# A change to a kernel

A Trainium2 kernel in raw Bass. Each change is traced through the code before it is run; then its result is given, and at the end why.

## The inputs

From the reference program:

~~~python
kernel_name = 'mk_hybrid_d4_jaxref_r8_7088c0'
~~~

The reference program's inputs, by name, type and shape:

~~~text
L0_attn_a_x: float32 [4, 512, 128]
L0_attn_a_c_attn_w: float32 [384, 128]
L0_attn_a_c_attn_b: float32 [384]
L0_attn_a_q2l_w: float32 [32, 8]
L0_attn_a_q2l_b: float32 [32]
L0_attn_a_kv2l_w: float32 [32, 8]
L0_attn_a_kv2l_b: float32 [32]
L0_attn_a_l2o_w: float32 [8, 32]
L0_attn_a_l2o_b: float32 [8]
L0_attn_a_wqk_w: float32 [32, 32]
L0_attn_a_wqk_b: float32 [32]
L0_attn_a_cproj_w: float32 [128, 128]
L0_attn_a_cproj_b: float32 [128]
L0_attn_b_w_qkv: float32 [384, 128]
L0_attn_b_w_fc: float32 [128, 128]
L0_attn_b_b_fc: float32 [128]
L0_attn_b_gamma: float32 [128]
L0_attn_b_beta: float32 [128]
L0_ffn_Wg: float32 [128, 8]
L0_ffn_W1: float32 [8, 128, 176]
L0_ffn_W2: float32 [8, 128, 176]
L0_ffn_W3: float32 [8, 176, 128]
L0_ffn_Ws1: float32 [128, 352]
L0_ffn_Ws2: float32 [128, 352]
L0_ffn_Ws3: float32 [352, 128]
L1_attn_a_norm_w: float32 [128]
L1_attn_a_a: float32 [16, 64, 64]
L1_attn_a_b: float32 [16, 8, 64]
L1_attn_a_c: float32 [16, 64, 8]
L1_attn_a_skip: float32 [16, 8]
L1_attn_a_w_out: float32 [128, 128]
L1_attn_a_b_out: float32 [128]
L1_attn_b_Wqkv: float32 [384, 128]
L1_attn_b_bqkv: float32 [384]
L1_attn_b_Wproj: float32 [128, 128]
L1_attn_b_bproj: float32 [128]
L1_attn_b_scale: float32 []
L1_ffn_router_weight: float32 [16, 128]
L1_ffn_e_bias: float32 [16]
L1_ffn_gate_w: float32 [16, 64, 128]
L1_ffn_up_w: float32 [16, 64, 128]
L1_ffn_down_w: float32 [16, 128, 64]
L1_ffn_sh_gate_w: float32 [128, 128]
L1_ffn_sh_up_w: float32 [128, 128]
L1_ffn_sh_down_w: float32 [128, 128]
L2_attn_a_in_proj_w: float32 [512, 128]
L2_attn_a_conv_w: float32 [256, 4]
L2_attn_a_conv_b: float32 [256]
L2_attn_a_x_proj_w: float32 [96, 256]
L2_attn_a_dt_proj_w: float32 [256, 64]
L2_attn_a_dt_proj_b: float32 [256]
L2_attn_a_A_log: float32 [256, 16]
L2_attn_a_D: float32 [256]
L2_attn_a_out_proj_w: float32 [128, 256]
L2_attn_b_in_proj_w: float32 [512, 128]
L2_attn_b_conv_w: float32 [256, 4]
L2_attn_b_conv_b: float32 [256]
L2_attn_b_x1_proj_w: float32 [40, 256]
L2_attn_b_dt1_proj_w: float32 [256, 8]
L2_attn_b_dt1_proj_b: float32 [256]
L2_attn_b_A1_log: float32 [256, 16]
L2_attn_b_D1: float32 [256]
L2_attn_b_x2_proj_w: float32 [40, 256]
L2_attn_b_dt2_proj_w: float32 [256, 8]
L2_attn_b_dt2_proj_b: float32 [256]
L2_attn_b_A2_log: float32 [256, 16]
L2_attn_b_D2: float32 [256]
L2_attn_b_out_proj_w: float32 [128, 256]
L2_ffn_w1_w: float32 [512, 128]
L2_ffn_w1_s: float32 [512]
L2_ffn_w2_w: float32 [512, 128]
L2_ffn_w2_s: float32 [512]
L2_ffn_h1_w: float32 [512, 512]
L2_ffn_h1_s: float32 [512]
L2_ffn_h2_w: float32 [512, 512]
L2_ffn_h2_s: float32 [512]
L2_ffn_w3_w: float32 [128, 512]
L2_ffn_w3_s: float32 [128]
L3_attn_a_Wq: float32 [256, 128]
L3_attn_a_Wk: float32 [256, 128]
L3_attn_a_Wv: float32 [256, 128]
L3_attn_a_Wo: float32 [128, 256]
L3_attn_b_Wk: float32 [128, 128]
L3_attn_b_Wv: float32 [128, 128]
L3_attn_b_Wr: float32 [128, 128]
L3_attn_b_Wo: float32 [128, 128]
L3_attn_b_time_decay: float32 [128]
L3_attn_b_time_first: float32 [128]
L3_ffn_phi_w: float32 [2048, 128]
L3_ffn_phi_b: float32 [2048]
L3_ffn_expert_w: float32 [64, 128, 128]
L3_ffn_expert_b: float32 [64, 128]
~~~

## The kernel

This version passes the check below. Parts that the changes do not touch are left out, as marked.

~~~python
from contextlib import ExitStack, contextmanager
import numpy as np
import concourse.bass as bass
from concourse import mybir
F32 = mybir.dt.float32
BF16 = mybir.dt.bfloat16
F16 = mybir.dt.float16
U32 = mybir.dt.uint32
ALU = mybir.AluOpType
ACT = mybir.ActivationFunctionType
AX = mybir.AxisListType
P = 128
BATCH, TIME = 4, 512
TOKENS = BATCH * TIME
CHUNK = 512
CHUNKS = TOKENS // CHUNK
TILES = TOKENS // P
QT = CHUNK // P
MASKED = -1e30
LOWEST = -3e38
HIGHEST = 3e38
# ... lines 22 to 28 left out
def stage(g, semaphores):
# ... lines 30 to 32 left out
    with ExitStack() as ctx:
        def sb(name, shape, dtype=F32):
            return ctx.enter_context(nc.sbuf_tensor(f"{name}_{n}", shape, dtype))
# ... lines 36 to 45 left out
def fixed(tensor, j):
    return tensor[:, j * CHUNK:(j + 1) * CHUNK]
class InnerNorm:
    SEMAPHORES = "n_centred n_squared n_var n_logged n_rstd n_normed"
    def __init__(self, g, sems, centre, var, sq, rstd, arrived=None, raised=None):
        self.g, self.centre, self.var, self.sq, self.rstd, self.arrived, self.raised = g, centre, var, sq, rstd, arrived, raised
        self.centred, self.squared, self.var_ready, self.logged, self.rstd_ready, self.normed = sems
# ... lines 53 to 56 left out
        nc.tensor.matmul(self.centre[c], g.centre, fixed(g.resid, c), start=True, stop=True).then_inc(self.centred, 1)
    def mean_chunk(self, pe, c):
        nc, g = self.g.nc, self.g
        pe.wait_ge(self.squared, c + 1)
# ... lines 61 to 73 stand in the diff
            act.wait_ge(self.centred, c + 1)
            nc.scalar.activation(self.sq[:, c, :], self.centre[c], ACT.Square).then_inc(self.squared, 1)
        def invert(c):
            act.wait_ge(self.var_ready, c + 1)
            nc.scalar.activation(self.rstd[:, c, :], self.var[c % 2], ACT.Ln, bias=g.eps5).then_inc(self.logged, 1)
            act.wait_ge(self.logged, c + 1)
            nc.scalar.activation(self.rstd[:, c, :], self.rstd[:, c, :], ACT.Exp, scale=-0.5).then_inc(self.rstd_ready, 1)
        if first == 0:
            nc.scalar.preload_act_table_set("natural_log_exp_and_others")
        for c in range(first, last):
            if c == first:
                square(c)
            if c + 1 < last:
                square(c + 1)
            invert(c)
    def vector(self, dve, c):
        nc, g = self.g.nc, self.g
        dve.wait_ge(self.rstd_ready, c + 1)
        if self.raised:
            nc.vector.scalar_tensor_tensor(out=fixed(g.normed, c), in0=self.centre[c], scalar=self.raised, in1=self.rstd[:, c, :],
                                           op0=ALU.mult, op1=ALU.mult).then_inc(self.normed, 1)
        else:
            nc.vector.tensor_tensor(fixed(g.normed, c), self.centre[c], self.rstd[:, c, :], ALU.mult).then_inc(self.normed, 1)
def latent_attention(g):
    nc, bank, w = g.nc, g.bank, g.w["l0a"]
    HEADS, HD, LAT, GROUPS, STEP = 16, 8, 32, 4, 4
    ITEMS = STEP * QT
    TURNS = CHUNKS * GROUPS
    RING, VALUES, FIRST = 12, 3, 1
    SCALE = LAT ** -0.5
    PARTS_DMA = 12 * 16
    MAXIMA = slice(96, 96 + 2 * STEP)
    with stage(g, InnerNorm.SEMAPHORES + " table_cast qkv_ready qkv_kept lat_ready turned roped qk_ready x_kept q1_kept k1_kept rest_ready k2_kept q2_kept low_kept "
                  "vlat_ready vl_kept v2_ready v_kept stacked0 stacked1 cleared score_ready max_ready maxt_ready hi_kept m_placed "
                  "st_ready exp_ready weighed logged inv_ready y_kept out_ready resid_done biased bounced_k bounced_q rows_set "
                  "max_twice sums_kept den_ready choice_made trimmed") as (sb, sems):
        (qkv_ready, qkv_kept, lat_ready, turned, roped, qk_ready, x_kept, q1_kept, k1_kept, rest_ready, k2_kept, q2_kept, low_kept,
         vlat_ready, vl_kept, v2_ready, v_kept, stacked0, stacked1, cleared, score_ready, max_ready, maxt_ready, hi_kept, m_placed,
         st_ready, exp_ready, weighed, logged, inv_ready, y_kept, out_ready, resid_done, biased, bounced_k, bounced_q, rows_set,
# ... lines 113 to 139 left out
        norm = InnerNorm(g, sems[:6], bank[2:6], bank[0:2], pt[:, 0:CHUNKS, :], pt[:, CHUNKS:2 * CHUNKS, :], g.x_loaded)
# ... lines 141 to 151 left out
        with nc.Block() as block:
            @block.tensor
            def _(pe):
# ... lines 155 to 164 left out
                def latents(i, m):
# ... lines 166 to 169 left out
                    if i == 0 and m == 1:
                        pe.wait_ge(norm.logged, CHUNKS)
# ... lines 172 to 193 left out
                def values(m):
                    pe.wait_ge(vl_kept, m + 1)
                    for kt in range(QT):
                        mm = nc.tensor.matmul(value_bank(m)[:, kt * LAT:(kt + 1) * LAT], vl[:, kt * P:(kt + 1) * P], w["l2o"],
                                              start=True, stop=True)
                    mm.then_inc(v2_ready, 1)
# ... lines 200 to 330 left out
            def _(act):
# ... lines 332 to 364 left out
                def log_sum(m):
                    act.wait_ge(den_ready, m + 1)
                    after(act, y_kept, m)
                    nc.scalar.activation(inv[:, :], VSUM, ACT.Ln).then_inc(logged, 1)
                def invert(m):
                    act.wait_ge(logged, m + 1)
# ... lines 371 to 415 left out
            def _(pool):
# ... lines 417 to 431 left out
                for q in range(TURNS * QT):
                    kt, first = q % QT, q * STEP % RING
# ... lines 434 to 453 left out
            def _(dve):
# ... lines 455 to 470 left out
                def left(i, m):
# ... lines 472 to 474 left out
                    nc.vector.tensor_tensor(rest[:, i, :], (kr, x)[i][:, :], (kp, qp)[i][:, m % 2, 0, :], ALU.subtract).then_inc(rest_ready, 1)
                def third(i, m):
# ... lines 477 to 479 left out
                    nc.vector.tensor_tensor((kp, qp)[i][:, m % 2, 2, :], rest[:, i, :], (kp, qp)[i][:, m % 2, 1, :],
                                            ALU.subtract).then_inc(low_kept, 1)
# ... lines 482 to 499 left out
                def place_maxima(m):
                    dve.wait_ge(hi_kept, m + 1)
                    nc.vector.scalar_tensor_tensor(out=qs1[MAXIMA, m % GROUPS, :, :],
# ... lines 503 to 505 left out
                                                   op0=ALU.mult, op1=ALU.subtract).then_inc(m_placed, 1)
# ... lines 507 to 573 left out
def chosen(nc, link, sb, name, values, pick, width):
    top = sb(f"{name}_top", [P, TILES, 8])
    rest = sb(f"{name}_rest", [P, TILES, width])
    for t in range(TILES):
        last = nc.vector.max(top[:, t, :], values[:, t, :])
    link(last)
    link(nc.vector.memset(top[:, :, pick:8], HIGHEST))
    for t in range(TILES):
        last = nc.vector.match_replace(rest[:, t, :], top[:, t, :], values[:, t, :], HIGHEST)
    link(last)
    link(nc.vector.tensor_tensor(rest[:], rest[:], values, ALU.not_equal))
    return top, rest
# ... lines 586 to 591 left out
        dve.wait_ge(step, count[0])
    def skip():
        count[0] += 1
    return link, skip
# ... lines 596 to 605 stand in the diff
        act.wait_ge(step, 5)
        nc.scalar.activation(self.e[:], self.e[:], ACT.Exp).then_inc(step, 1)
    def vector(self, nc, dve, step, sb, scores, weights, between):
        link, skip = linked(dve, step, between)
        top, picked = chosen(nc, link, sb, "r_e", scores[:], 2, 8)
        den = sb("r_den", [P, TILES])
        wide = [P, TILES, 8]
        link(nc.vector.tensor_tensor(self.e[:], scores[:], top[:, :, 0:1].broadcast_to(wide), ALU.subtract))
        dve.wait_ge(step, 6)
        skip()
        link(nc.vector.tensor_tensor(picked[:], picked[:], self.e[:], ALU.mult))
        link(nc.vector.tensor_reduce(den[:], picked[:], AX.X, ALU.add))
        link(nc.vector.reciprocal(den[:], den[:]))
        return nc.vector.tensor_tensor(weights, picked[:], den[:].unsqueeze(2).broadcast_to(wide), ALU.mult)
# ... lines 620 to 629 stand in the diff
    def scalar(self, nc, act, step):
        pass
    def vector(self, nc, dve, step, sb, scores, weights, between):
        link, _ = linked(dve, step, between)
        wide = [P, TILES, 16]
        biased = sb("r_biased", wide)
        hi = sb("r_hi", [P, TILES, 4, 2])
        lo = sb("r_lo", [P, TILES, 4, 2])
        best = sb("r_best", [P, TILES, 4])
        next1 = sb("r_next1", [P, TILES, 4])
        next2 = sb("r_next2", [P, TILES, 4])
        group = sb("r_group", [P, TILES, 8])
        total = sb("r_total", [P, TILES])
        tt = nc.vector.tensor_tensor
        link(nc.vector.memset(group[:], LOWEST))
        link(tt(biased[:], scores[:], self.g.w["l1f"]["e_bias"].unsqueeze(1).broadcast_to(wide), ALU.add))
        pairs = biased[:].rearrange("p t (q a) -> p t q a", a=2)
        pair = lambda x: x[:].rearrange("p t q a -> p t (q a)")
        link(tt(pair(hi), pairs[:, :, :, 0], pairs[:, :, :, 1], ALU.max))
        link(tt(pair(lo), pairs[:, :, :, 0], pairs[:, :, :, 1], ALU.min))
        link(tt(best[:], hi[:, :, :, 0], hi[:, :, :, 1], ALU.max))
        link(tt(next1[:], hi[:, :, :, 0], hi[:, :, :, 1], ALU.min))
        link(tt(next2[:], lo[:, :, :, 0], lo[:, :, :, 1], ALU.max))
        link(tt(next1[:], next1[:], next2[:], ALU.max))
        link(tt(group[:, :, 0:4], best[:], next1[:], ALU.add))
        _, g1 = chosen(nc, link, sb, "r_g", group[:], 2, 8)
        quads = lambda x: x[:].rearrange("p t (q a) -> p t q a", a=4)
        link(tt(quads(biased), quads(biased), g1[:, :, 0:4].unsqueeze(3).broadcast_to([P, TILES, 4, 4]),
                ALU.mult))
        _, hot = chosen(nc, link, sb, "r_e", biased[:], 4, 16)
        link(tt(weights, scores[:], hot[:], ALU.mult))
        link(nc.vector.tensor_reduce(total[:], weights, AX.X, ALU.add))
        link(nc.vector.tensor_scalar(total[:], total[:], self.TINY, None, ALU.add))
        link(nc.vector.reciprocal(total[:], total[:]))
        link(nc.vector.tensor_scalar(total[:], total[:], self.SCALE, None, ALU.mult))
# ... lines 665 to 685 stand in the diff
        edges = [k * router.width for k in range(experts) if m * P < k * router.width < (m + 1) * P]
        cut = edges[0] if edges else m * P + P // 2
        return [(0, cut - m * P, m * P // router.width), (cut - m * P, P, cut // router.width)]
    def routed_before(i):
        return i // EACH * ROUTED + max(0, i % EACH - SHARED)
    with stage(g, InnerNorm.SEMAPHORES + " gate_ready up_ready gated product_done weighed down_done resid_done cleared logit_ready "
                  "score_kept step weight_ready turned turn_kept stored found_most x1_kept x_cut most_kept most_turned top_kept most_spread scaled "
                  "scales_ready hi_made raised lo_made " + " ".join(f"spread{k}" for k in range(SLOTS))) as (sb, sems):
        (gate_ready, up_ready, gated, product_done, weighed, down_done, resid_done, cleared, logit_ready, score_kept, step,
         weight_ready, turned, turn_kept, stored, found_most, x1_kept, x_cut, most_kept, most_turned, top_kept, most_spread, scaled,
         scales_ready, hi_made, raised, lo_made) = sems[6:33]
        spread_in = sems[33:]
        wide = nc.dram_tensor(f"f_wide_{g.count}", (CHUNKS, 32, CHUNK), F32).ap()
        gate = sb("f_gate", [P, 2, CHUNK])
        hid = sb("f_hid", [P, RING, CHUNK])
# ... lines 701 to 707 stand in the diff
        scores = sb("r_scores", [P, TILES, experts])
        weights = sb("r_weights", [P, TILES, 32])
        flat = sb("r_flat", [P, CHUNK])
        router.e = sb("r_exp", [P, TILES, 8])
        with nc.Block() as block:
            @block.tensor
# ... lines 714 to 720 stand in the diff
                    if i >= 2:
# ... lines 722 to 733 stand in the diff
                    nc.tensor.matmul(bank[i % 2 * 2], w["gate"][:, m * P:(m + 1) * P], fixed(g.normed, c),
                                     start=True, stop=True).then_inc(gate_ready, 1)
                    if i >= 2:
                        pe.wait_ge(product_done, i - 1)
                    nc.tensor.matmul(bank[i % 2 * 2 + 1], w["up"][:, m * P:(m + 1) * P], fixed(g.normed, c),
                                     start=True, stop=True).then_inc(up_ready, 1)
                def three_products(home, matrix, m, c):
                    nc.tensor.matmul(home, cut_of(0, matrix, m), fixed(x_parts[:, 0, :], c), start=True, stop=False)
                    nc.tensor.matmul(home, cut_of(0, matrix, m), fixed(x_parts[:, 1, :], c), start=False, stop=False)
# ... lines 743 to 749 stand in the diff
                    nc.tensor.matmul(LOGITS[:, CHUNK - P - 1:CHUNK - P], g.ones_row, top[:, :], start=True, stop=True).then_inc(most_spread, 1)
                def down(i):
                    c, k = i // EACH, i % EACH
                    m = order[k]
                    if k == 0 and c < 2:
                        pe.wait_ge(norm.logged, CHUNKS)
                    elif k == 0:
                        pe.wait_ge(resid_done, c - 1)
                    if k < SHARED:
                        pe.wait_ge(product_done, i + 1)
                    else:
                        pe.wait_ge(weighed, routed_before(i) + 1)
                    nc.tensor.matmul(bank[4 + c % 2], w["down"][:, m * P:(m + 1) * P], hid[:, i % RING, :],
                                     start=(k == 0), stop=(k == EACH - 1)).then_inc(down_done, 1)
                def logits():
                    for t in range(TILES):
                        if t % QT == 0:
                            pe.wait_ge(norm.normed, t // QT + 1)
                        mm = nc.tensor.matmul(LOGITS[:, t * experts:(t + 1) * experts], g.normed[:, t * P:(t + 1) * P],
                                              w["router"], start=True, stop=True)
                    mm.then_inc(logit_ready, 1)
                def turn():
                    pe.wait_ge(weight_ready, 1)
                    for t in range(TILES):
                        at = slice(32 * (t // QT), 32 * (t // QT) + 32)
# ... lines 775 to 790 stand in the diff
                    if i >= LAG:
                        down(i - LAG)
            @block.scalar
            def _(act):
                def make_hi(matrix):
                    if matrix == 0:
                        act.wait_ge(scales_ready, 1)
                    nc.scalar.activation(cut[:, 0, matrix * COLS:(matrix + 1) * COLS], w[("gate", "up", "down")[matrix]], ACT.Copy,
                                         scale=raising).then_inc(hi_made, 1)
                norm.scalar(act)
                for i in range(ALL):
                    if i == router.SQUASH_AT:
# ... lines 803 to 809 stand in the diff
                        nc.scalar.copy(flat[:, :], TURNED).then_inc(turn_kept, 1)
                    act.wait_ge(gate_ready, i + 1)
                    if i >= 2:
# ... lines 813 to 826 stand in the diff
                    if matrix == 0:
                        pool.wait_ge(scales_ready, 1)
                    else:
                        pool.wait_ge(lo_made, matrix)
                    nc.gpsimd.tensor_scalar(left[:, 0:COLS], w[kind], raising, None, ALU.mult).then_inc(raised, 1)
                    pool.wait_ge(raised, matrix + 1)
                    pool.wait_ge(hi_made, matrix + 1)
                    here = slice(matrix * COLS, (matrix + 1) * COLS)
# ... lines 835 to 841 stand in the diff
                cut_inputs(3)
            @block.vector
            def _(dve):
                def product(i):
                    dve.wait_ge(up_ready, i + 1)
                    dve.wait_ge(gated, i + 1)
                    if i >= RING:
                        dve.wait_ge(down_done, i - RING + 1)
# ... lines 850 to 860 stand in the diff
                    nc.vector.tensor_reduce(found[:, matrix:matrix + 1], w[("gate", "up", "down")[matrix]], AX.X, ALU.max,
                                            apply_absolute_value=True).then_inc(found_most, 1)
                def keep_most():
                    dve.wait_ge(found_most, MATRICES)
                    nc.vector.tensor_reduce(most, found[:, 0:MATRICES], AX.X, ALU.max).then_inc(most_kept, 1)
                def make_scales():
                    dve.wait_ge(most_spread, 1)
                    nc.vector.tensor_scalar(most, LOGITS[:, CHUNK - P - 1:CHUNK - P], SMALLEST, None, ALU.max).then_inc(scaled, 1)
                    dve.wait_ge(scaled, 1)
                    nc.vector.reciprocal(lowering, most).then_inc(scaled, 1)
                    nc.vector.tensor_scalar(inverse, most, 1.0 / (W_RAISED * X_RAISED), None, ALU.mult)
                    dve.wait_ge(scaled, 2)
                    nc.vector.tensor_scalar(raising, lowering, W_RAISED, None, ALU.mult).then_inc(scales_ready, 1)
                def weigh(i):
                    n = routed_before(i)
                    dve.wait_ge(spread_in[n % SLOTS], (n // SLOTS + 1) * PIECES)
                    dve.wait_ge(product_done, i + 1)
                    nc.vector.tensor_tensor(hid[:, i % RING, :], hid[:, i % RING, :], share[:, n % SLOTS, :],
                                            ALU.mult).then_inc(weighed, 1)
                def add(c):
# ... lines 881 to 905 stand in the diff
                    if 0 <= j < ALL and j % EACH >= SHARED:
                        weigh(j)
                    j = i - LAG - 2
                    if j >= 0 and j % EACH == EACH - 1:
                        add(j // EACH)
            @block.sync
            def _(sp):
# ... lines 913 to 917 left out
                for n in range(CHUNKS * ROUTED):
                    if n >= SLOTS:
                        sp.wait_ge(weighed, n - SLOTS + 1)
                    for low, high, e in pieces(router.routed[n % ROUTED]):
# ... lines 922 to 927 left out
def plain_attention(g):
    nc, bank, w = g.nc, g.bank, g.w["l0b"]
    SCALE = P ** -0.5
    Q, K, V, H = bank[0], bank[1], bank[2], bank[3]
    with stage(g, InnerNorm.SEMAPHORES + " q_ready k_ready v_ready q_kept k_kept vsum_ready score_ready max_ready negated exp_ready "
                  "sum_inv row_ready diag_ready spread_ready fc_ready fc_kept scaled h_ready centred squared var_ready logged "
                  "rstd_ready normed resid_done") as (sb, sems):
        (q_ready, k_ready, v_ready, q_kept, k_kept, vsum_ready, score_ready, max_ready, negated, exp_ready, sum_inv, row_ready,
         diag_ready, spread_ready, fc_ready, fc_kept, scaled, h_ready, centred, squared, var_ready, logged, rstd_ready, normed,
         resid_done) = sems[6:]
        norm = InnerNorm(g, sems[:6], bank[0:4], bank[4:6], sb("n_sq", [P, CHUNKS, CHUNK]), sb("n_rs", [P, CHUNKS, CHUNK]))
# ... lines 939 to 953 left out
        with nc.Block() as block:
            @block.tensor
            def _(pe):
# ... lines 957 to 968 left out
                def values(b):
                    pe.wait_ge(norm.normed, max(3, b + 1))
                    if b >= 1:
                        pe.wait_ge(fc_kept, b)
                    if b >= 2:
                        pe.wait_ge(logged, b - 1)
                    nc.tensor.matmul(V, w["wqkv"][:, 2 * P:3 * P], fixed(g.normed, b), start=True, stop=True).then_inc(v_ready, 1)
                def scores(b):
                    pe.wait_ge(q_kept, b + 1)
                    pe.wait_ge(k_kept, b + 1)
                    if b == 0:
                        pe.wait_ge(norm.logged, CHUNKS)
# ... lines 981 to 1028 left out
            def _(act):
                def log(b):
# ... lines 1031 to 1033 left out
                    nc.scalar.activation(rstd[:, :], V, ACT.Ln, bias=g.eps5).then_inc(logged, 1)
                def root(b):
                    act.wait_ge(logged, b + 1)
# ... lines 1037 to 1072 left out
            def _(dve):
# ... lines 1074 to 1100 left out
                for b in range(CHUNKS + 2):
# ... lines 1102 to 1105 left out
                    if b < CHUNKS:
                        dve.wait_ge(v_ready, b + 1)
                        nc.vector.tensor_reduce(vsum[:, b:b + 1], V, AX.X, ALU.add).then_inc(vsum_ready, 1)
                    if 1 <= b <= CHUNKS:
                        hidden(b - 1)
                    if b < CHUNKS:
                        for qt in range(QT):
                            n = b * QT + qt + 1
                            dve.wait_ge(score_ready, n)
                            nc.vector.tensor_reduce(mx[:, b, qt:qt + 1], bank[4 + qt], AX.X, ALU.max).then_inc(max_ready, 1)
                            dve.wait_ge(max_ready, n)
                            nc.vector.tensor_scalar(neg[:, b, qt:qt + 1], mx[:, b, qt:qt + 1], -SCALE, None, ALU.mult).then_inc(negated, 1)
def recurrent_heads(g):
    nc, bank, w = g.nc, g.bank, g.w["l1a"]
    PAIRS, BLOCK = 8, 32
    GROUP = PAIRS // 2
    WIDTH = GROUP * BATCH
    BLOCKS, SPAN, RING = TIME // BLOCK, 128, 64
# ... lines 1124 to 1126 left out
    with stage(g, InnerNorm.SEMAPHORES + " weights_bounded a1_kept a_split b_raised b1_kept b_rest b2_kept b_rest2 b3_kept b_spread "
# ... lines 1128 to 1132 left out
        drive, state, first, rest = (drive0, drive1), (state0, state1), (first0, first1), (rest0, rest1)
# ... lines 1134 to 1143 left out
        x_parts = sb("h_xparts", [P, 2, TIME, BATCH], F16)
# ... lines 1145 to 1148 left out
        norm = InnerNorm(g, sems[:6], bank[0:4], bank[4:6], early[:, 0], early[:, 1])
        def columns_of(blk, grp):
            return bank[2 * (blk % 2) + grp].rearrange("p (s c) -> p s c", c=WIDTH)
        with nc.Block() as block:
            @block.tensor
            def _(pe):
                def mean_square(j):
                    pe.wait_ge(squared, j + 1)
                    if j >= 2:
                        pe.wait_ge(logged, j - 1)
# ... lines 1159 to 1186 left out
                def advance(i, grp):
                    here = columns_of(i // BLOCK, grp)[:, i % BLOCK, :]
# ... lines 1189 to 1194 left out
                    pe.wait_ge(first[grp], i)
# ... lines 1196 to 1228 left out
            def _(act):
                def invert(j):
                    act.wait_ge(ms_ready, j + 1)
                    nc.scalar.activation(fixed(rms, j), bank[6 + j % 2], ACT.Ln, bias=g.eps4).then_inc(logged, 1)
                    act.wait_ge(logged, j + 1)
# ... lines 1234 to 1251 left out
            def _(pool):
# ... lines 1253 to 1257 left out
                nc.gpsimd.tensor_tensor(b_left[:, :], w["b"], b_cut[:, 0, :], ALU.subtract).then_inc(b_rest, 1)
# ... lines 1259 to 1261 left out
                nc.gpsimd.tensor_tensor(b_left[:, :], b_left[:, :], b_cut[:, 1, :], ALU.subtract).then_inc(b_rest2, 1)
# ... lines 1263 to 1271 left out
                nc.gpsimd.tensor_tensor(c_left[:, :], w["c"], c_parts[:, 0, :], ALU.subtract).then_inc(c_rest, 1)
# ... lines 1273 to 1275 left out
                nc.gpsimd.tensor_tensor(c_left[:, :], c_left[:, :], c_parts[:, 1, :], ALU.subtract).then_inc(c_rest2, 1)
                pool.wait_ge(c_rest2, 1)
                nc.gpsimd.tensor_copy(c_parts[:, 2, :], c_left[:, :]).then_inc(c_split, 1)
                def cut_inputs(blk):
                    steps = slice(blk * BLOCK, (blk + 1) * BLOCK)
                    nc.gpsimd.tensor_copy(x_parts[:, 0, steps, :], xt[:, steps, :]).then_inc(x1_kept, 1)
                    pool.wait_ge(x1_kept, blk + 1)
                    nc.gpsimd.tensor_tensor(x_parts[:, 1, steps, :], xt[:, steps, :], x_parts[:, 0, steps, :], ALU.subtract).then_inc(x_split, 1)
# ... lines 1284 to 1289 left out
            def _(dve):
# ... lines 1291 to 1304 left out
                nc.vector.scalar_tensor_tensor(out=a_part[1], in0=at[:, :], scalar=RAISED, in1=a_part[0],
                                               op0=ALU.mult, op1=ALU.subtract).then_inc(a_split, 1)
# ... lines 1307 to 1313 left out
                nc.vector.tensor_copy(x_parts[:, 0, 0:BLOCK, :], xt[:, 0:BLOCK, :]).then_inc(x1_kept, 1)
                dve.wait_ge(x1_kept, 1)
                nc.vector.tensor_tensor(x_parts[:, 1, 0:BLOCK, :], xt[:, 0:BLOCK, :], x_parts[:, 0, 0:BLOCK, :], ALU.subtract).then_inc(x_split, 1)
                for i in range(TIME):
                    for grp in range(2):
                        dve.wait_ge(state[grp], i + 1)
                        nc.vector.tensor_scalar(ring[:, i % RING, grp, 0, :], now[:, grp, :], RAISED, None, ALU.mult).then_inc(first[grp], 1)
                        dve.wait_ge(first[grp], i + 1)
                        nc.vector.scalar_tensor_tensor(out=ring[:, i % RING, grp, 1, :], in0=now[:, grp, :], scalar=RAISED,
                                                       in1=ring[:, i % RING, grp, 0, :], op0=ALU.mult, op1=ALU.subtract).then_inc(rest[grp], 1)
# ... lines 1324 to 1341 left out
def cumulative_attention(g):
    nc, bank, w = g.nc, g.bank, g.w["l1b"]
# ... lines 1344 to 1346 left out
    with stage(g, InnerNorm.SEMAPHORES + " set_up shifts_ready falls_ready proj_ready shifted lowered exp_ready v_kept raised_k raised_q kv_done ksum "
                  "kvsum weighed den_ready logged inverted numer y_ready out_ready resid_done") as (sb, sems):
        (set_up, shifts_ready, falls_ready, proj_ready, shifted, lowered, exp_ready, v_kept, raised_k, raised_q, kv_done, ksum, kvsum, weighed, den_ready,
         logged, inverted, numer, y_ready, out_ready, resid_done) = sems[6:]
        norm = InnerNorm(g, sems[:6], bank[0:4], bank[4:6], sb("n_sq", [P, CHUNKS, CHUNK]), sb("n_rs", [P, CHUNKS, CHUNK]))
# ... lines 1352 to 1367 left out
        with nc.Block() as block:
            @block.tensor
            def _(pe):
# ... lines 1371 to 1384 left out
                def denominator(b):
                    pe.wait_ge(weighed, b + 1)
                    if b == 0:
                        pe.wait_ge(norm.logged, CHUNKS)
                    else:
                        pe.wait_ge(logged, b)
# ... lines 1391 to 1412 left out
            def _(act):
# ... lines 1414 to 1428 left out
                def invert(b):
# ... lines 1430 to 1432 left out
                    nc.scalar.activation(inv[:, :], DEN, ACT.Ln, bias=tiny[:, 0:1]).then_inc(logged, 1)
                    act.wait_ge(logged, b + 1)
# ... lines 1435 to 1469 left out
                def add(b):
                    dve.wait_ge(out_ready, b + 1)
                    nc.vector.scalar_tensor_tensor(out=fixed(g.resid, b), in0=OUT, scalar=w["bproj"], in1=fixed(g.resid, b),
                                                   op0=ALU.add, op1=ALU.add).then_inc(resid_done, 1)
# ... lines 1474 to 1496 left out
def scans_and_dense(g):
    nc, bank = g.nc, g.bank
# ... lines 1499 to 1574 left out
    with stage(g, InnerNorm.SEMAPHORES + " tables_cast decay_ready negated through_ready minus_ready taps_ready turned_over conv_ready conv_kept z_there z_kept "
# ... lines 1576 to 1586 left out
        wide = nc.dram_tensor(f"s_wide_{g.count}", (TURNS, 32, CHUNK), F32).ap()
        decay = sb("s_decay", [P, 3, 2 * N])
        skip = sb("s_skip", [P, 2, 2])
        through = sb("s_through", [P, 2, 2, P])
# ... lines 1591 to 1608 left out
        norm = InnerNorm(g, sems[:6], bank[4:8], bank[2:4], dbu[:, 0:4, 0, :], dbu[:, 0:4, 1, :])
# ... lines 1610 to 1631 left out
        def bc_rows(t):
            first = 64 if t < CHUNKS else 32
# ... lines 1634 to 1638 left out
        with nc.Block() as block:
# ... lines 1640 to 1935 left out
            def _(act):
# ... lines 1937 to 1961 left out
                def keep_gate(j, half):
                    act.wait_ge(pre_ready, pre_at[("gate", j, half)] + 1)
# ... lines 1964 to 1966 left out
                def squash(ju, jz):
# ... lines 1968 to 1971 left out
                    if jz is not None:
                        act.wait_ge(pre_free, pre_at[("gate", jz, 1)] + 1)
# ... lines 1974 to 2212 left out
            def _(dve):
# ... lines 2214 to 2236 left out
                def gate(j, half):
# ... lines 2238 to 2242 left out
                def add(j):
                    dve.wait_ge(pre_ready, pre_at[("out", j)] + 1)
                    x = fixed(g.resid, j % CHUNKS)
                    nc.vector.tensor_tensor(x, x, PRE, ALU.add).then_inc(pre_free, 1)
                def product(d, i):
                    m = ORDER[i]
                    dve.wait_ge(spare_ready, spare_at[(d, ("up", m))] + 1)
# ... lines 2250 to 2356 left out
def unit_attention(g):
    nc, bank, w = g.nc, g.bank, g.w["l3a"]
# ... lines 2359 to 2361 left out
    with stage(g, InnerNorm.SEMAPHORES + " proj_ready v_ready lowered exp_ready raised squared ss_ready rooted logged inv_ready unit_ready "
# ... lines 2363 to 2370 left out
        left = sb("u_left", [96, TOKENS])
        y = sb("u_y", [P, 2, 2, CHUNK])
        ORDER = (0, 2, 1, 3)
        norm = InnerNorm(g, sems[:6], (bank[6], bank[7], bank[0], bank[1]), bank[4:6], qk[:, 1, :, :], st)
# ... lines 2375 to 2377 left out
        with nc.Block() as block:
            @block.tensor
            def _(pe):
# ... lines 2381 to 2430 left out
                def values(s):
                    b, p, kt = place(s)
                    pe.wait_ge(v_kept, b * 2 + 2)
                    for j in range(2):
                        pe.wait_ge(masked, 2 * s + j + 1)
                        if kt == 0 and s:
                            pe.wait_ge(y_ready, (2 * b + p - 1) * 2 + j + 1)
                        nc.tensor.matmul(bank[6 + j][:, kt * P:CHUNK], vw[:, b % 2, kt, 2 * p + j, :], st[:, (2 * s + j) % 4, kt * P:CHUNK],
                                         start=(kt == 0), stop=(kt == QT - 1)).then_inc(pv_ready, 1)
# ... lines 2440 to 2591 left out
                def add(b):
                    dve.wait_ge(out_ready, b + 1)
                    nc.vector.tensor_tensor(fixed(g.resid, b), fixed(g.resid, b), bank[5], ALU.add).then_inc(resid_done, 1)
# ... lines 2595 to 2613 left out
def decayed_sum(g):
    nc, bank, w = g.nc, g.bank, g.w["l3b"]
    HOME = ((6, 7, 0), (1, 2, 3))
    with stage(g, InnerNorm.SEMAPHORES + " rate_ready decay_ready bonus_ready filled spread first_set proj_ready k_kept gate_ready kv_ready "
# ... lines 2618 to 2620 left out
        norm = InnerNorm(g, sems[:6], bank[0:4], bank[4:6], sb("n_sq", [P, CHUNKS, CHUNK]), sb("n_rs", [P, CHUNKS, CHUNK]))
# ... lines 2622 to 2626 left out
        gate = sb("w_gate", [P, 2, CHUNK])
        s = sb("w_s", [P, 1 + CHUNK])
        both = sb("w_both", [P, CHUNK])
# ... lines 2630 to 2695 left out
                def add(b):
                    dve.wait_ge(out_ready, b + 1)
                    nc.vector.tensor_tensor(fixed(g.resid, b), fixed(g.resid, b), bank[4 + b % 2], ALU.add).then_inc(resid_done, 1)
# ... lines 2699 to 2715 left out
def soft_experts(g):
    nc, bank, w = g.nc, g.bank, g.w["l3f"]
# ... lines 2718 to 2723 left out
    with ExitStack() as ctx:
        yt = ctx.enter_context(nc.sbuf_tensor(f"x_yt_{g.count}", [P, STILES, P], F32))
        with stage(g, InnerNorm.SEMAPHORES + " turned xt_kept logit_ready max_ready lowered raw_kept exp_ready "
# ... lines 2727 to 2735 left out
            UNIT = 2
# ... lines 2737 to 2778 left out
            with nc.Block() as block:
# ... lines 2780 to 2999 left out
                def _(dve):
# ... lines 3001 to 3060 left out
                    for u in range(UNITS):
                        dve.wait_ge(weighed, u + 1)
                        first = (u - 1) * UNIT if u else TILES - UNIT
# ... lines 3064 to 3066 left out
                def _(sp):
# ... lines 3068 to 3072 left out
                    for u in range(1, UNITS):
# ... lines 3074 to 3083 left out
                        first = (u - 1) * UNIT
# ... lines 3085 to 3208 left out
def build(nc, args, places, first=0, last=99):
    g = Core(nc)
    with ExitStack() as ctx:
        def sb(name, shape, dtype=F32):
            return ctx.enter_context(nc.sbuf_tensor(name, shape, dtype))
        g.resid = sb("resid", [P, TOKENS])
        g.normed = sb("normed", [P, TOKENS])
        g.mark = sb("mark", [P, 1])[:, :]
        g.mark2 = sb("mark2", [P, 2])
        psum = ctx.enter_context(nc.psum_tensor("psum", [P, 8, CHUNK], F32))
        g.bank = [psum[:, i, :] for i in range(8)]
        g.banks = Banks(psum)
        g.loaded, g.w, g.cut, g.cut_scale, g.cuts_made = {}, {}, {}, {}, set()
# ... lines 3222 to 3233 left out
        g.ident_bf, g.before, g.ones3 = (cbf[n] for n in ("ident", "before", "ones3"))
# ... lines 3235 to 3288 left out
        for part, blocks in ((slice(0, 1), ("l0a",)), (slice(1, 4), ("l0f", "l0b")),
# ... lines 3290 to 3293 left out
            with ExitStack() as turn:
                place_weights([k for k in blocks if k not in tensors],
                              lambda name, shape: turn.enter_context(nc.sbuf_tensor(name, shape, F32)))
                if "l0a" in blocks:
                    g.wide = turn.enter_context(nc.sbuf_tensor("c_wide", [P, widths["cbf"]], F32))[:, :]
# ... lines 3299 to 3302 left out
                for k in blocks:
                    if "gate" in places[k]:
                        wide = 2 * places[k]["gate"][2]
                        g.cut[k] = turn.enter_context(nc.sbuf_tensor(f"cut_{k}", [P, 2, wide], F16))
# ... lines 3307 to 3326 left out
        self.psum = psum
# ... lines 3328 to 3359 left out
~~~

## The check

Each version is built for the chip and then run in the instruction-level simulator with its race detector on. The run must end, and the outputs must be finite and agree with the reference within bounds. A version can fail by a data race, a semaphore race, a deadlock, NaN or inf, wrong values, a read of memory that it has not written, or a refusal by the build. The simulator fills memory that was never written with NaN and refuses most reads of bytes that still belong to an earlier tile.

## Change 1, to the kernel above

~~~diff
--- before.py
+++ after.py
@@ -61,13 +61,15 @@
         if c >= 2:
             pe.wait_ge(self.logged, c - 1)
         nc.tensor.matmul(self.var[c % 2], g.mean_of, self.sq[:, c, :], start=True, stop=True).then_inc(self.var_ready, 1)
-    def tensor(self, pe, first=0, last=CHUNKS):
+    def tensor(self, pe, first=0, last=CHUNKS, behind=()):
         for c in range(first, last):
             if c == first:
                 self.centre_chunk(pe, c)
             if c + 1 < last:
                 self.centre_chunk(pe, c + 1)
             self.mean_chunk(pe, c)
+            if c - first < len(behind):
+                behind[c - first]()
     def scalar(self, act, first=0, last=CHUNKS):
         nc, g = self.g.nc, self.g
         def square(c):
@@ -596,10 +598,10 @@
 class TopTwoRouter:
     pack, squash, experts = "l0f", ACT.Copy, 8
     shared, routed, width = (11, 12, 13), tuple(range(11)), 176
-    LAG, AHEAD, LOGITS_AT, SQUASH_AT, EXP_AT, TURN_AT, KEEP_AT = 15, 2, 1, 1, 5, 9, 9
-    TURN_MOST_AT, TOP_AT, SPREAD_MOST_AT, SCALE_AT, CUT_AT = 3, 1, 4, 2, (5, 6, 9)
-    WEIGHTS_EARLY = False
-    BESIDE = {2: (1,), 4: (2,), 5: (3, 4), 9: (5,)}
+    AHEAD, LOGITS_AT, SQUASH_AT, TURN_AT, KEEP_AT = 2, 1, 1, 9, 9
+    TURN_MOST_AT, TOP_AT, SPREAD_MOST_AT, SCALE_AT, CUT_AT = 3, 1, 4, 2, (5, 6)
+    LAGS, EXPS_AT, WEIGHTS_EARLY = (15, 19), (5, 6), False
+    BESIDES = ({2: (1,), 4: (2,), 5: (3, 4), 9: (5,)}, {1: (1,), 2: (2,), 3: (3, 4), 5: (5,), 8: (6,)})
     def __init__(self, g):
         self.g = g
     def scalar(self, nc, act, step):
@@ -620,10 +622,9 @@
 class GroupedRouter:
     pack, squash, experts = "l1f", ACT.Sigmoid, 16
     shared, routed, width = (8,), tuple(range(8)), 64
-    LAG, AHEAD, LOGITS_AT, SQUASH_AT, EXP_AT, TURN_AT, KEEP_AT = 24, 2, 1, 1, None, 17, 17
-    TURN_MOST_AT, TOP_AT, SPREAD_MOST_AT, SCALE_AT, CUT_AT = 2, 0, 3, 1, (3, 4, 6)
-    WEIGHTS_EARLY = True
-    BESIDE = {n: (k + 1,) for k, n in enumerate((3, 6, 8, 9, 10, 12, 13, 14, 15, 17, 18, 19, 20, 21, 22))}
+    AHEAD, LOGITS_AT, SQUASH_AT, TURN_AT, KEEP_AT = 2, 1, 1, 18, 18
+    LAGS, EXPS_AT, WEIGHTS_EARLY = (27, 27), (None, None), True
+    BESIDES = 2 * ({n: (k + 1,) for k, n in enumerate((3, 6, 8, 9, 10, 12, 13, 14, 15, 17, 18, 19, 20, 21, 22))},)
     SCALE, TINY = 2.5, 1e-20
     def __init__(self, g):
         self.g = g
@@ -665,21 +666,22 @@
         return tt(weights, weights, total[:].unsqueeze(2).broadcast_to(wide), ALU.mult)
 def gated_experts(g, router):
     nc, bank, w = g.nc, g.bank, g.w[router.pack]
-    experts, LAG = router.experts, router.LAG
+    again = int(router.pack in g.cuts_made)
+    g.cuts_made.add(router.pack)
+    experts, LAG, BESIDE, EXP_AT = router.experts, router.LAGS[again], router.BESIDES[again], router.EXPS_AT[again]
+    cuts_first, cuts_beside = not again and router.WEIGHTS_EARLY, not again and not router.WEIGHTS_EARLY
     order = router.shared + router.routed
     SHARED, ROUTED, EACH = len(router.shared), len(router.routed), len(order)
     ALL = CHUNKS * EACH
     RING, SLOTS, PIECES = LAG + 3, 12, 2 * 16
     LOGITS, TURNED = bank[6], bank[7]
     X_RAISED = 2.0 ** 12
-    CUT_FROM, SOON, PARTS_RING = EACH, 4, 6
+    CUT_FROM = EACH if cuts_beside else 0
     COLS = w["down"].shape[1]
     cut, scale = g.cut[router.pack], g.cut_scale[router.pack]
     most, inverse, raising, lowering, both_scale, out_scale = (scale[:, k:k + 1] for k in range(6))
     W_RAISED, H_RAISED, SMALLEST = 2.0 ** 14, 0.5, 1e-9
     MATRICES = 2
-    makes_cuts = router.pack not in g.cuts_made
-    g.cuts_made.add(router.pack)
     def cut_of(part, matrix, m):
         return cut[:, part, matrix * COLS + m * P:matrix * COLS + (m + 1) * P]
     def pieces(m):
@@ -701,7 +703,7 @@
         norm = InnerNorm(g, sems[:6], bank[0:4], bank[4:6], hid[:, RING - 2 * CHUNKS:RING - CHUNKS, :], hid[:, RING - CHUNKS:RING, :],
                          raised=X_RAISED)
         x_parts = sb("f_xparts", [P, 2, TOKENS], F16)
-        left = sb("f_left", [P, PARTS_RING * CHUNK])
+        left = sb("f_left", [P, COLS]) if cuts_beside else None
         top = sb("f_top", [1, 1])
         found = sb("f_found", [P, 3])
         share = sb("f_share", [P, SLOTS, CHUNK])
@@ -714,7 +716,9 @@
             def _(pe):
                 def gate_up(i):
                     c, m = i // EACH, order[i % EACH]
-                    if i < 2:
+                    if CUT_FROM == 0 and i == 0:
+                        pe.wait_ge(norm.normed, 1)
+                    elif i < 2:
                         pe.wait_ge(norm.normed, 2 * i + 2)
                     elif i == 2:
                         pe.wait_ge(norm.normed, CHUNKS)
@@ -722,12 +726,15 @@
                         pe.wait_ge(gated, i - 1)
                     if i >= CUT_FROM:
                         if i % EACH == 0:
-                            pe.wait_ge(x_cut, c)
-                        if makes_cuts and i == CUT_FROM:
+                            pe.wait_ge(x_cut, c + (CUT_FROM == 0))
+                        if not again and i == CUT_FROM:
                             pe.wait_ge(lo_made, 1)
                         three_products(bank[i % 2 * 2], 0, m, c).then_inc(gate_ready, 1)
-                        pe.wait_ge(product_done, i - 1)
-                        if makes_cuts and i == CUT_FROM:
+                        if i >= 2:
+                            pe.wait_ge(product_done, i - 1)
+                        elif i == 0:
+                            pe.wait_ge(norm.normed, 2)
+                        if not again and i == CUT_FROM:
                             pe.wait_ge(lo_made, 2)
                         three_products(bank[i % 2 * 2 + 1], 1, m, c).then_inc(up_ready, 1)
                         return
@@ -743,7 +750,8 @@
                     return nc.tensor.matmul(home, cut_of(1, matrix, m), fixed(x_parts[:, 0, :], c), start=False, stop=True)
                 def turn_most():
                     pe.wait_ge(most_kept, 1)
-                    pe.wait_ge(score_kept, 1)
+                    if cuts_beside:
+                        pe.wait_ge(score_kept, 1)
                     nc.tensor.matmul(LOGITS[0:1, CHUNK - P:CHUNK], most, g.ident, start=True, stop=True).then_inc(most_turned, 1)
                 def spread_most():
                     pe.wait_ge(top_kept, 1)
@@ -775,16 +783,16 @@
                         mm = nc.tensor.matmul(TURNED[at, t % QT * P:(t % QT + 1) * P], weights[:, t, :], g.ident,
                                               start=True, stop=True)
                     mm.then_inc(turned, 1)
-                norm.tensor(pe)
+                norm.tensor(pe, behind=(turn_most, spread_most) if cuts_first else ())
                 pe.wait_ge(g.loaded[router.pack], 16)
                 for i in range(ALL + LAG):
                     if i == router.LOGITS_AT:
                         logits()
                     if i == router.TURN_AT:
                         turn()
-                    if makes_cuts and i == router.TURN_MOST_AT:
+                    if cuts_beside and i == router.TURN_MOST_AT:
                         turn_most()
-                    if makes_cuts and i == router.SPREAD_MOST_AT:
+                    if cuts_beside and i == router.SPREAD_MOST_AT:
                         spread_most()
                     if i < ALL:
                         gate_up(i)
@@ -803,7 +811,7 @@
                         act.wait_ge(logit_ready, 1)
                         nc.scalar.activation(scores[:], LOGITS[:, 0:TILES * experts].rearrange("p (t e) -> p t e", e=experts),
                                              router.squash, scale=1.0 / X_RAISED).then_inc(score_kept, 1)
-                    if i == router.EXP_AT:
+                    if i == EXP_AT:
                         router.scalar(nc, act, step)
                     if i == router.KEEP_AT:
                         act.wait_ge(turned, 1)
@@ -813,14 +821,16 @@
                         act.wait_ge(product_done, i - 1)
                     nc.scalar.activation(gate[:, i % 2, :], bank[i % 2 * 2], ACT.Silu,
                                          scale=inverse if i >= CUT_FROM else 1.0 / X_RAISED).then_inc(gated, 1)
-                    if makes_cuts and i in router.CUT_AT[0:2]:
+                    if cuts_beside and i in router.CUT_AT:
                         make_hi(router.CUT_AT.index(i))
             @block.gpsimd
             def _(pool):
                 def cut_inputs(c):
                     pool.wait_ge(norm.normed, c + 1)
+                    if CUT_FROM == 0 and c == 1:
+                        pool.wait_ge(x_cut, 1)
                     nc.gpsimd.tensor_copy(fixed(x_parts[:, 0, :], c), fixed(g.normed, c)).then_inc(x1_kept, 1)
-                    pool.wait_ge(x1_kept, c)
+                    pool.wait_ge(x1_kept, c + (CUT_FROM == 0))
                     nc.gpsimd.tensor_tensor(fixed(x_parts[:, 1, :], c), fixed(g.normed, c), fixed(x_parts[:, 0, :], c), ALU.subtract).then_inc(x_cut, 1)
                 def make_lo(matrix):
                     kind = ("gate", "up", "down")[matrix]
@@ -835,7 +845,7 @@
                     nc.gpsimd.tensor_tensor(cut[:, 1, here], left[:, 0:COLS], cut[:, 0, here], ALU.subtract).then_inc(lo_made, 1)
                 nc.gpsimd.memset(weights[:], 0.0).then_inc(cleared, 1)
                 cut_inputs(1)
-                if makes_cuts:
+                if cuts_beside:
                     make_lo(0)
                     make_lo(1)
                 cut_inputs(2)
@@ -850,11 +860,13 @@
                     nc.vector.scalar_tensor_tensor(out=hid[:, i % RING, :], in0=bank[i % 2 * 2 + 1],
                                                    scalar=inverse if i >= CUT_FROM else 1.0 / X_RAISED,
                                                    in1=gate[:, i % 2, :], op0=ALU.mult, op1=ALU.mult).then_inc(product_done, 1)
-                    if makes_cuts and i == router.TOP_AT:
-                        dve.wait_ge(most_turned, 1)
-                        nc.vector.tensor_reduce(top[:, :], LOGITS[0:1, CHUNK - P:CHUNK], AX.X, ALU.max).then_inc(top_kept, 1)
-                    if makes_cuts and i == router.SCALE_AT:
+                    if cuts_beside and i == router.TOP_AT:
+                        keep_top()
+                    if cuts_beside and i == router.SCALE_AT:
                         make_scales()
+                def keep_top():
+                    dve.wait_ge(most_turned, 1)
+                    nc.vector.tensor_reduce(top[:, :], LOGITS[0:1, CHUNK - P:CHUNK], AX.X, ALU.max).then_inc(top_kept, 1)
                 def find_most(matrix):
                     if matrix == 0:
                         dve.wait_ge(g.loaded[router.pack], 16)
@@ -881,25 +893,51 @@
                     dve.wait_ge(down_done, (c + 1) * EACH)
                     nc.vector.tensor_tensor(fixed(g.resid, c), fixed(g.resid, c), bank[4 + c % 2], ALU.add).then_inc(resid_done, 1)
                 def between(n):
-                    for i in router.BESIDE.get(n, ()):
+                    for i in BESIDE.get(n, ()):
                         product(i)
-                if makes_cuts and router.WEIGHTS_EARLY:
+                def make_cuts(matrix):
+                    here = slice(matrix * COLS, (matrix + 1) * COLS)
+                    kind = ("gate", "up")[matrix]
+                    if matrix == 0:
+                        dve.wait_ge(scales_ready, 1)
+                    nc.vector.tensor_scalar(cut[:, 0, here], w[kind], raising, None, ALU.mult).then_inc(hi_made, 1)
+                    dve.wait_ge(hi_made, matrix + 1)
+                    nc.vector.scalar_tensor_tensor(out=cut[:, 1, here], in0=w[kind], scalar=raising, in1=cut[:, 0, here],
+                                                   op0=ALU.mult, op1=ALU.subtract).then_inc(lo_made, 1)
+                def cut_first_inputs():
+                    dve.wait_ge(norm.normed, 1)
+                    nc.vector.tensor_copy(fixed(x_parts[:, 0, :], 0), fixed(g.normed, 0)).then_inc(x1_kept, 1)
+                    dve.wait_ge(x1_kept, 1)
+                    nc.vector.tensor_tensor(fixed(x_parts[:, 1, :], 0), fixed(g.normed, 0), fixed(x_parts[:, 0, :], 0),
+                                            ALU.subtract).then_inc(x_cut, 1)
+                if cuts_first:
                     for matrix in range(MATRICES):
                         find_most(matrix)
                     keep_most()
-                for c in range(CHUNKS):
-                    norm.vector(dve, c)
-                if makes_cuts and not router.WEIGHTS_EARLY:
+                    keep_top()
+                norm.vector(dve, 0)
+                if CUT_FROM == 0:
+                    cut_first_inputs()
+                if cuts_first:
+                    make_scales()
+                norm.vector(dve, 1)
+                if cuts_first:
+                    make_cuts(0)
+                norm.vector(dve, 2)
+                if cuts_first:
+                    make_cuts(1)
+                norm.vector(dve, 3)
+                if cuts_beside:
                     find_most(0)
                 product(0)
-                if makes_cuts and not router.WEIGHTS_EARLY:
+                if cuts_beside:
                     for matrix in range(1, MATRICES):
                         find_most(matrix)
                     keep_most()
                 dve.wait_ge(score_kept, 1)
                 dve.wait_ge(cleared, 1)
                 router.vector(nc, dve, step, sb, scores, weights[:, :, 0:experts], between).then_inc(weight_ready, 1)
-                for i in range(sum(map(len, router.BESIDE.values())) + 1, ALL + LAG + 3):
+                for i in range(sum(map(len, BESIDE.values())) + 1, ALL + LAG + 3):
                     if i < ALL:
                         product(i)
                     j = i - LAG + router.AHEAD
~~~

### Trace

1. Hunks in order.
- `InnerNorm.tensor` gains `behind`, callables run on PE after `mean_chunk(c)`.
- `TopTwoRouter`: `LAGS` (15, 19), `EXPS_AT` (5, 6), two `BESIDES`, `CUT_AT` (5, 6).
- `GroupedRouter`: lag 24 to 27, `TURN_AT`/`KEEP_AT` 17 to 18; `TURN_MOST_AT`, `TOP_AT`, `SPREAD_MOST_AT`, `SCALE_AT`, `CUT_AT` go.
- `gated_experts`: `again`, `cuts_first`, `cuts_beside`; `CUT_FROM` is 0 unless `cuts_beside`; `SOON`, `PARTS_RING`, `makes_cuts` go.
- `f_left` becomes `[P, COLS]` or None.
- PE: `gate_up` waits on `normed`, `x_cut`, `lo_made`, `product_done` for banks 0 to 3; `turn_most` drops `score_kept` in one mode (bank 6).
- ACT: `EXP_AT`, guard on `make_hi`.
- Pool: `cut_inputs` waits on `x_cut`, `x1_kept`.
- DVE: `keep_top`, `make_cuts`, `cut_first_inputs`, interleaved with `norm.vector`.

2. Modes. First TopTwo: `cuts_beside`, CUT_FROM = 14, lag 15 and old beside table, so nearly the old code. Second TopTwo: CUT_FROM 0, cuts already stored. First Grouped: `cuts_first`, CUT_FROM 0. A later Grouped: CUT_FROM 0 only. Are the dropped Grouped names still read? `router.TOP_AT`, `SCALE_AT`, `CUT_AT`, `TURN_MOST_AT` and `SPREAD_MOST_AT` all stand behind `cuts_beside and`, which short-circuits for Grouped. `left` None is read only in `make_lo`, called under `if cuts_beside`. No name error in the printed lines.

3. Space. `hid` has LAG+3 slots of 2 KiB. Grouped: 27 to 30 slots, +6 KiB, minus the 12 KiB `left`. Second TopTwo: 18 to 22, +8 KiB, minus 12. First TopTwo: `left` 12 KiB to 14·128·4 = 7 KiB. Every stage shrinks.

4. Does PE hang in the early cuts? PE: centre 0, 1, mean 0, `turn_most` waits `most_kept` 1. DVE begins with `find_most(0)`, `find_most(1)`, `keep_most`, which need only `g.loaded`; `most_kept` arrives. DVE `keep_top` waits `most_turned`, which needs PE's mean 0, needing `squared` 1 from ACT's `square(0)`: no DVE dependency. PE then issues centre 2, mean 1 (`squared` 2; ACT issues `square(1)` before `invert(0)`), then `spread_most` on `top_kept` 1. DVE goes on to `norm.vector(0)` (`rstd_ready` 1), then `make_scales` on `most_spread`. PE mean 2 waits `logged` 1, from ACT alone. No cycle.

5. Bank 6 without `score_kept`. `turn_most` writes columns 384..511, DVE reads them, `spread_most` waits `top_kept` and writes column 383, DVE reads it after `most_spread`. The old guard kept PE off ACT's score read; that read now follows `logits()` at i = 1. Could `logits()` collide with `make_scales` reading bank 6? PE reaches i = 1 only after `gate_up(0)`, which waits `lo_made` 1; that follows `scales_ready`, whose chain follows the column read through `scaled`. Ordered. Norm uses banks 0 to 5 only.

6. `gate_up` over the norm's centre banks. i = 0: `normed` 1, `x_cut` 1, `lo_made` 1, then bank 0. Centre 0 has been read by ACT (before `rstd_ready`) and by DVE (`normed` 1). Then `elif i == 0: pe.wait_ge(norm.normed, 2)` before bank 1: centre 1 is done. i = 1: `normed` 4 before banks 2 and 3. i = 2: `gated` 1 for bank 0, `product_done` 1 for bank 1. At i = EACH the wait is `x_cut` 2, chunk 1. The last chunk waits 4, and the producers give 1 (DVE) plus 3 (Pool).

7. Two engines now raise `x1_kept` and `x_cut`. Can Pool's increment satisfy DVE's wait `x1_kept` 1? Pool at c = 1 first waits `x_cut` 1, and DVE raises that only after its own `x1_kept` wait. Pool then waits `x1_kept` 2, 3, 4, each met by its own copy. PE's `x_cut` 1 can be met only by DVE. The first TopTwo keeps c, with Pool alone. `hi_made` and `lo_made` have one incrementing engine per mode. No semaphore race.

8. `make_cuts` operands: fp32 `w`, per-partition scalar `raising`, fp16 `cut` in SBUF. `raising` is waited through `scales_ready`; `cut[:, 0]` through `hi_made`; `w` through the `g.loaded` wait in `find_most(0)`. Is `inverse`, written with no increment, seen by ACT at i = 0? The later `raising` write on DVE raises `scales_ready`, DVE then waits it, cuts, and PE's `gate_ready` follows. The Trainium skill calls the VectorE queue strict FIFO and says a semaphore removes a stale same-engine read; here several waited DVE instructions lie after `inverse`. For `again`, `inverse` was made in an earlier block and lies in `g.cut_scale`.

9. Values. Both `make_lo` and `make_cuts` give w·raising − hi. Silu and product use `inverse` for all i, matching three products for all i. fp16 x: a centred norm over 128 gives at most √128·4096, about 46341, below fp16's range. Chunk 0 behaves as chunks 1 to 3.

10. Second TopTwo router. Links: 1 to 4 in `chosen`, 5 subtract, 6 by ACT, then 7, 8, 9. Lines 586 to 591 are left out, but old keys 2, 4, 5, 9 show numbers after the count. New keys 1, 2, 3, 5, 8 all occur. ACT's exp stands at i = 6, after gating 0..5. DVE at key 5 runs product(5), needing `gated` 6, already issued before exp; exp needs `step` 5, raised before product(5). Does key 3 with products 3 and 4 stall? ACT gating 4 needs `product_done` 3 (0..2 done) and PE `gate_up(4)` the same. Product 6 at key 8 needs gating 6, after exp. The exp increment is awaited before that. No cycle; the loop resumes at 7.

11. Grouped, `TURN_AT` 18. Products 1..15 run in the router. PE before turn issued `gate_up(17)`, needing `product_done` 16: products 0..15. ACT `KEEP_AT` 18 waits `turned`, and PE issues `turn()` before `gate_up(18)`. The loop starts at 16, with weigh j = 16 − 25 < 0, so none is skipped; for the second TopTwo 7 − 17 < 0.

12. Longer lag. Product(i) waits `down_done` i − LAG − 2, satisfied by PE iterations before i − 2. `add(j)` follows product(j+LAG+2); `down(j)` came in PE iteration j+LAG. A next chunk's `down` waits only the add two chunks earlier. Norm scratch: slots RING−8..RING−1 (22..29 for 30) are written by products only after DVE's `norm.vector(3)`. Safe.

13. Forecast. No fault was found. The riskiest access is PE's first three products into bank 0 and bank 1 during the norm, closed by `pe.wait_ge(norm.normed, 2)` and the first `normed` wait; next is the shared `x_cut`, closed by `pool.wait_ge(x_cut, 1)`. Remaining doubt lies in lines left out. A pass is expected.

Verdict before the run: it passes the check (chance of passing: 87 in 100).

### Result

The version passed the check. It also gave the right result on a Trainium2 chip.

## Why change 1 passed

A near version failed with a data race:

~~~text
PsumBankConflict: PSUM bank conflict (core 0): PE WRITE(psum) and the earlier DVE READ(psum) both use PSUM bank 1, partitions 0-31, and nothing orders them: the earlier instruction is DVE instruction #988 and engine PE is only synchronized with DVE instructions through #987.
[cut]
~~~

From that version to this one:

~~~diff
--- before.py
+++ after.py
@@ -718,5 +718,5 @@
                     c, m = i // EACH, order[i % EACH]
                     if CUT_FROM == 0 and i == 0:
-                        pe.wait_ge(norm.logged, CHUNKS)
+                        pe.wait_ge(norm.normed, 1)
                     elif i < 2:
                         pe.wait_ge(norm.normed, 2 * i + 2)
@@ -733,4 +733,6 @@
                         if i >= 2:
                             pe.wait_ge(product_done, i - 1)
+                        elif i == 0:
+                            pe.wait_ge(norm.normed, 2)
                         if not again and i == CUT_FROM:
                             pe.wait_ge(lo_made, 2)
~~~

It could most easily have broken where `gate_up(0)` writes banks 0 and 1 while the norm still runs. `self.centre` is `bank[0:4]`, so bank 1 holds the centred chunk 1, which `norm.vector(dve, 1)` reads on DVE.

The near version waited for `norm.logged` at `CHUNKS`. That count comes from ACT's Ln instructions and says nothing of DVE's reads. Its next wait, `x_cut` at 1, comes from `cut_first_inputs()`, which DVE runs just before `norm.vector(dve, 1)` when the cuts already exist. This fits the message: PE is synchronized through DVE #987, and the unordered reader is #988. Likely #987 is the instruction that raises `x_cut` and #988 is that norm product, in a repeated experts block; the message names neither. Where cuts are made first, `lo_made` at 1 comes after `norm.vector(dve, 1)`.

The added `pe.wait_ge(norm.normed, 2)` stands before the bank 1 products, and the second `normed` increment sits on the read itself. Bank 0 was already covered by `x_cut` at 1; `norm.normed` at 1 states it directly. ACT's square of chunk 1 precedes `rstd_ready`, hence `normed` too.

The rule comes from the message and the Trainium skill's PSUM page: two engines on one bank and quadrant must be ordered by a semaphore.

The trace in hindsight. The forecast was right. Step 6 decided it: it put `normed` 2 before bank 1 and tied it to the read of centre 1, the very pair behind the near version's message. Step 13 ranked that access as the riskiest.



Step 10 rested partly on left-out lines: most of `linked`, with the call of `between`, is not printed, and the keys were inferred from the old table. The result settles, for the simulator, that those keys cause no deadlock or wrong value; the chip run also gave the right result. It likewise settles the shared `x_cut` and `x1_kept` counts of step 7 under the checker.

To carry over. When a matmul is moved up to overlap an earlier phase in the same PSUM banks, check for each bank that the wait comes from, or follows, its last reader on every engine, in every mode of the block; another engine's progress count does not cover that reader unless that engine had waited for it.
